# A change to a kernel

A Trainium2 kernel in Tile for eight cores. Each change is traced through the code before it is run; then its result is given, and at the end why.

## The inputs

From the reference program:

~~~python
kernel_name = 'mk_conv_seq_d1_conv_nchw512_r2_243efe'
_drawn_inputs = setup_float32
def setup_float32(seed: int=0):
    np.random.seed(seed)
    _w = jnp.asarray
    def _rec_inputs():
        import jax
        import jax.numpy as jnp
        _gk = jax.random.key(0)
        x = -9.26e-05 + 0.9999 * jax.random.normal(jax.random.fold_in(_gk, 1), (32, 256, 48, 48), jnp.float32)
        return x
    x = _rec_inputs()
    def _L0_conv_setup():
        import jax, jax.numpy as jnp
        import numpy as np
        G = 32
        EPS = 1e-05
        N_ITER = 10
        def isqrt_newton_schulz(A, num_iters):
            B, dim, _ = A.shape
            normA = jnp.linalg.norm(A.reshape(B, -1), axis=1)[:, None, None]
            Y = A / normA
            I = jnp.eye(dim, dtype=A.dtype)[None]
            Z = jnp.broadcast_to(I, A.shape)
            for _ in range(num_iters):
                T = 0.5 * (3.0 * I - Z @ Y)
                Y = Y @ T
                Z = T @ Z
            return Z / jnp.sqrt(normA)
        key = jax.random.key(0)
        kx, kw, kb = jax.random.split(key, 3)
        x = jax.random.normal(kx, (32, 256, 48, 48), dtype=jnp.float32)
        weight1 = jnp.eye(G, dtype=jnp.float32)[None] + 0.01 * jax.random.normal(kw, (1, G, G), dtype=jnp.float32)
        bias1 = 0.01 * jax.random.normal(kb, (1, G, 1), dtype=jnp.float32)
        return {'x': x, 'weight1': weight1, 'bias1': bias1}
    _L0_conv_all = _L0_conv_setup()
    _L0_conv_in = {k: v for k, v in _L0_conv_all.items() if k in ('weight1', 'bias1')}
    del _L0_conv_all
    return {'x': x, 'L0_conv_weight1': _L0_conv_in['weight1'], 'L0_conv_bias1': _L0_conv_in['bias1']}
def setup_float32(seed=0):
    import zlib
    import numpy as np
    out = dict(_drawn_inputs(seed))
    spreads = {}
    factors = {'L0_conv_bias1': 5.583}
    for name, (base, spread) in spreads.items():
        noise = np.random.default_rng([zlib.crc32(name.encode()), seed]).standard_normal(out[name].shape)
        drawn = base * np.exp(spread * noise) if base else spread * noise
        out[name] = jnp.asarray(drawn.astype(out[name].dtype))
    for name, factor in factors.items():
        out[name] = (out[name] * factor).astype(out[name].dtype)
    return out
def setup_inputs():
    return {k: jnp.asarray(v).astype(jnp.bfloat16) for k, v in setup_float32(0).items()}
~~~

## The kernel

This version passes the check below.

~~~python
import ml_dtypes
import numpy as np
import concourse.bass as bass
from concourse import mybir
from concourse.libnrt import PhysicalAddress
from concourse.replica_groups import get_dma_mask_from_physical
BF = mybir.dt.bfloat16
F32 = mybir.dt.float32
ALU = mybir.AluOpType
ACT = mybir.ActivationFunctionType
ENG = mybir.EngineType
G = 32
HW = 48 * 48
NT = 18
NS = 4
M = 8 * HW
EPS = 1e-5
N_ITER = 10
XS = 130
def input_shard_spec():
    return {"x": (("core_a", "core_b", "hbm"), None, None, None)}
def _tables():
    p = np.arange(128)
    same_g = (p[:, None] % G == p[None, :] % G).astype(np.float32)
    same_k = (p[:, None] // G == p[None, :] // G).astype(np.float32)
    eye32 = np.eye(128, 32, dtype=np.float32)
    parts = {
        "negi": -np.eye(128) / M,
        "sel": same_g[:, :G],
        "eye": eye32,
        "neps": -EPS * eye32,
        "one": np.ones((128, 32)),
        "nine": 9.0 * eye32,
        "neg3": -3.0 * eye32,
        "fold": same_g / M,
        "mask": same_k,
    }
    off, cols, o = {}, [], 0
    for k, v in parts.items():
        off[k] = (o, v.shape[1])
        cols.append(v.astype(np.float32))
        o += v.shape[1]
    return np.concatenate(cols, axis=1), off
def kernel(tc, ins, outs):
    nc = tc.nc
    x, w1, b1 = ins["x"], ins["L0_conv_weight1"], ins["L0_conv_bias1"]
    out = outs[0]
    tab_np, off = _tables()
    tab_d = nc.inline_tensor(tab_np, name="tab")
    id_d = nc.inline_tensor(np.eye(128).astype(ml_dtypes.bfloat16), name="ident")
    R = slice(0, 32)
    with (
        tc.sbuf_pool(name="res", bufs=1) as res,
        tc.sbuf_pool(name="wk", bufs=2) as wk,
        tc.psum_pool(name="pb", bufs=4) as pb,
        tc.psum_pool(name="pg", bufs=1) as pg,
        tc.psum_pool(name="ps", bufs=3) as ps,
    ):
        recv = res.tile([128, 28, HW], BF, name="recv")
        X = [[res.tile([128, HW], BF, name=f"x{s}_{h}") for h in range(2)] for s in range(NS)]
        tab = res.tile([128, tab_np.shape[1]], F32, name="tab_sb")
        ident = res.tile([128, 128], BF, name="ident_sb")
        w_sb = res.tile([32, 32], BF, name="w_sb")
        wt_sb = res.tile([32, 32], BF, name="wt_sb")
        u0 = res.tile([32, 32], F32, name="u0")
        u03 = res.tile([32, 32], F32, name="u03")
        b_sb = res.tile([128, 1], BF, name="b_sb")
        bias = res.tile([128, 1], F32, name="bias")
        zero = res.tile([128, 512], BF, name="zero")
        xts = [res.tile([128, 2 * NT, XS], BF, name=f"xt{i}") for i in range(2)]
        def T(name, rows=slice(0, 128)):
            o, n = off[name]
            return tab[rows, o : o + n]
        def load(s, h, lo, hi, eng):
            eng.dma_start(
                out=X[s][h][:, lo:hi], in_=x[s, h * 128 : (h + 1) * 128].rearrange("p a b -> p (a b)")[:, lo:hi]
            )
        def big():
            return pb.tile([128, 512], F32, name="big")
        def warm(n):
            wm = big()
            nc.tensor.matmul(wm[:, 0:n], lhsT=zero[:, 0:128], rhs=zero[:, 0:n], start=True, stop=True)
        def fill(f, n=512):
            for r in range(4):
                c = (r + 1) % 4
                nc.tensor.matmul(
                    f[32 * c : 32 * c + 32, 0:n],
                    lhsT=zero[32 * r : 32 * r + 32, 0:32],
                    rhs=zero[32 * r : 32 * r + 32, 0:n],
                    start=True,
                    stop=True,
                    tile_position=(32 * r, 32 * c),
                )
        def gram(s, cuts, dve):
            xt = xts[s % 2]
            g = pg.tile([128, 129], F32, name="gram")
            n = 0
            def turn(h, a, d, b):
                nc.vector.transpose(
                    xt[:, h * NT + a : h * NT + d, 0:128], X[s][h][:, a * 128 : d * 128].rearrange("p (t c) -> p t c", c=128)
                )
                for lo in range(d, b, 5):
                    hi = min(lo + 5, b)
                    tp = big()[:].bitcast(BF)
                    for t in range(lo, hi):
                        nc.tensor.transpose(tp[:, (t - lo) * 128 : (t - lo + 1) * 128], X[s][h][:, t * 128 : (t + 1) * 128], ident[:])
                    nc.scalar.copy(
                        xt[:, h * NT + lo : h * NT + hi, 0:128], tp[:, 0 : (hi - lo) * 128].rearrange("p (t c) -> p t c", c=128)
                    )
            def mul(h, a, d, b):
                nonlocal n
                for u in range(h * NT + a, h * NT + b):
                    nc.tensor.matmul(g[:], lhsT=xt[:, u, 0:128], rhs=xt[:, u, 0:129], start=(n == 0), stop=(n == 2 * NT - 1))
                    n += 1
            pieces = [(h, a, a + d, b) for (a, b), d in zip(zip(cuts, cuts[1:]), dve) for h in range(2)]
            for i, p in enumerate(pieces):
                turn(*p)
                if i > 1:
                    mul(*pieces[i - 2])
            for p in pieces[-2:]:
                mul(*p)
            return g
        def cov(s, g):
            gs = wk.tile([128, 129], F32, name="gs")
            nc.vector.tensor_copy(gs[:], g[:])
            sc = gs[:, 128:129]
            r_ps = ps.tile([1, 32], F32, name="sm")
            nc.tensor.matmul(r_ps[:], lhsT=sc, rhs=T("sel"), start=True, stop=True)
            c_ps = ps.tile([32, 32], F32, name="sm")
            for k in range(4):
                nc.tensor.matmul(c_ps[:], lhsT=T("negi")[:, 32 * k : 32 * k + 32], rhs=gs[:, 32 * k : 32 * k + 32], start=(k == 0), stop=False)
            rp = wk.tile([1, 32], F32, name="rp")
            nc.scalar.mul(rp[:], r_ps[:], 1.0 / M)
            nc.tensor.matmul(c_ps[:], lhsT=T("eye", R), rhs=T("neps", R), start=False, stop=False)
            nc.tensor.matmul(c_ps[:], lhsT=rp[:], rhs=rp[:], start=False, stop=True)
            return c_ps, sc
        def mean_sum(sc):
            m_ps = ps.tile([128, 1], F32, name="sm")
            nc.tensor.matmul(m_ps[:], lhsT=T("fold"), rhs=sc, start=True, stop=True)
            return m_ps
        def chain(s, c_ps, sc):
            A = wk.tile([32, 32], F32, name="A")
            nc.vector.tensor_scalar(A[:], c_ps[:], -1.0, None, ALU.mult)
            F = None
            if s == 0:
                F = big()
                fill(F)
            aa = ps.tile([32, 32], F32, name="sm")
            nc.tensor.matmul(aa[:], lhsT=A[:], rhs=A[:], start=True, stop=True)
            sq = wk.tile([32, 32], F32, name="sq")
            rs = wk.tile([32, 1], F32, name="rs")
            nc.scalar.activation(sq[:], A[:], ACT.Square, accum_out=rs[:])
            q_ps = ps.tile([32, 1], F32, name="sm")
            nc.tensor.matmul(q_ps[:], lhsT=T("one", R), rhs=rs[:], start=True, stop=True)
            m_ps = mean_sum(sc)
            if s == 0:
                fill(F)
                fill(F)
            A6 = wk.tile([32, 32], F32, name="A6")
            nc.vector.tensor_scalar(A6[:], A[:], 6.0, None, ALU.mult)
            rq = wk.tile([32, 1], F32, name="rq")
            nc.vector.reciprocal(rq[:], q_ps[:])
            rn = wk.tile([32, 1], F32, name="rn")
            nc.scalar.activation(rn[:], rq[:], ACT.Sqrt)
            mc = wk.tile([128, 1], F32, name="mc")
            nc.scalar.mul(mc[:], m_ps[:], -1.0)
            rq4 = wk.tile([32, 1], F32, name="rq4")
            nc.vector.tensor_scalar(rq4[:], rq[:], 0.25, None, ALU.mult)
            W = wk.tile([32, 32], F32, name="W")
            nc.vector.scalar_tensor_tensor(W[:], aa[:], rn[:], A6[:], ALU.mult, ALU.subtract)
            p2 = ps.tile([32, 32], F32, name="sm")
            nc.tensor.matmul(p2[:], lhsT=A[:], rhs=W[:], start=True, stop=True)
            A2 = wk.tile([32, 32], F32, name="A2")
            nc.vector.tensor_scalar(A2[:], A[:], rn[:], 2.25, ALU.mult, ALU.mult)
            if s == 0:
                fill(F)
            cf = wk.tile([32, 1], F32, name="cf")
            nc.scalar.activation(cf[:], rn[:], ACT.Sqrt, scale=0.25**N_ITER)
            u_ps = ps.tile([32, 32], F32, name="sm")
            nc.tensor.matmul(u_ps[:], lhsT=A[:], rhs=u0[:], start=True, stop=True)
            P = wk.tile([32, 32], F32, name="P")
            nc.vector.scalar_tensor_tensor(P[:], p2[:], rq4[:], A2[:], ALU.mult, ALU.add)
            U = wk.tile([32, 32], F32, name="U")
            nc.vector.scalar_tensor_tensor(U[:], u_ps[:], rn[:], u03[:], ALU.mult, ALU.subtract)
            cpos = 0
            if s == 0:
                fill(F)
            for k in range(1, N_ITER - 1):
                last = k == N_ITER - 2
                p1 = ps.tile([32, 32], F32, name="sm")
                nc.tensor.matmul(p1[:], lhsT=P[:], rhs=P[:], start=True, stop=True)
                p2 = ps.tile([32, 32], F32, name="sm")
                nc.tensor.matmul(p2[:], lhsT=T("nine", R), rhs=P[:], start=True, stop=False)
                if s == 0:
                    fill(F)
                W = wk.tile([32, 32], F32, name="W")
                nc.vector.scalar_tensor_tensor(W[:], P[:], -6.0, p1[:], ALU.mult, ALU.add)
                u_ps = ps.tile([32, 32], F32, name="sm")
                nc.tensor.matmul(u_ps[:], lhsT=T("neg3", R), rhs=U[:], start=True, stop=False)
                nc.tensor.matmul(u_ps[:], lhsT=P[:], rhs=U[:], start=False, stop=True)
                nc.tensor.matmul(p2[:], lhsT=P[:], rhs=W[:], start=False, stop=True)
                if s == 0:
                    fill(F)
                U = wk.tile([32, 32], F32, name="U")
                if last:
                    nc.scalar.mul(U[:], u_ps[:], cf[:])
                else:
                    nc.scalar.copy(U[:], u_ps[:])
                    if s == 0 and cpos < 2 * HW:
                        h, lo = divmod(cpos, HW)
                        v = X[0][h][:, lo : lo + HW // 3]
                        nc.scalar.activation(v, v, ACT.Identity, bias=mc[:])
                        cpos += HW // 3
                Pn = wk.tile([32, 32], F32, name="P")
                nc.vector.tensor_scalar(Pn[:], p2[:], 0.25, None, ALU.mult)
                P = Pn
            return P, U, mc
        def apply(s, P, U, mc):
            f_ps = ps.tile([128, 32], F32, name="sm")
            for k in range(4):
                nc.tensor.matmul(f_ps[32 * k : 32 * k + 32, :], lhsT=T("neg3", R), rhs=U[:], start=True, stop=False)
            for k in range(4):
                nc.tensor.matmul(f_ps[32 * k : 32 * k + 32, :], lhsT=P[:], rhs=U[:], start=False, stop=True)
            W = wk.tile([128, 4, 32], BF, name="AT")
            nc.vector.tensor_tensor(
                W[:], f_ps[:].unsqueeze(1).broadcast_to([128, 4, 32]), T("mask").rearrange("p (k g) -> p k g", k=4), ALU.mult
            )
            Wf = W[:].rearrange("p k g -> p (k g)")
            be = bias
            if s:
                mh = wk.tile([128, 2], BF, name="mh")
                nc.scalar.copy(mh[:, 0:1], mc[:])
                nc.vector.tensor_tensor(mh[:, 1:2], mc[:], mh[:, 0:1], ALU.subtract)
                b_ps = ps.tile([128, 1], F32, name="sm")
                nc.tensor.matmul(b_ps[:], lhsT=Wf, rhs=mh[:, 0:1], start=True, stop=False)
                nc.tensor.matmul(b_ps[:], lhsT=Wf, rhs=mh[:, 1:2], start=False, stop=True)
                be = wk.tile([128, 1], F32, name="be")
                nc.vector.tensor_tensor(be[:], bias[:], b_ps[:], ALU.add)
            i = 0
            for h in range(2):
                ed = [0, 256, 512, 1024, 1536, 2048, HW] if s == 0 and h == 0 else [0, 512, 1024, 1536, 2048, HW]
                for lo, hi in zip(ed, ed[1:]):
                    y = big()
                    nc.tensor.matmul(y[:, 0 : hi - lo], lhsT=Wf, rhs=X[s][h][:, lo:hi], start=True, stop=True)
                    dst = X[s][h][:, lo:hi]
                    if i % 2 == 0:
                        nc.scalar.activation(dst, y[:, 0 : hi - lo], ACT.Identity, bias=be[:])
                    else:
                        nc.vector.tensor_scalar(dst, y[:, 0 : hi - lo], be[:], None, ALU.add)
                    i += 1
        cuts0, dve0 = [0, 5, 10, 14, 18], [2, 2, 2, 2]
        with tc.manual_schedule(engines={ENG.PE, ENG.DVE, ENG.Activation, ENG.Pool}):
            nc.vector.memset(zero[:], 0.0)
            for xt in xts:
                nc.gpsimd.memset(xt[:, :, 128:130], 1.0)
            nc.scalar.dma_start(out=ident[:], in_=id_d[:])
            for i, (a, b) in enumerate(zip(cuts0, cuts0[1:])):
                for h in range(2):
                    load(0, h, a * 128, b * 128, nc.scalar if i == 1 else nc.sync)
            nc.scalar.preload_act_table(ACT.Sqrt)
            nc.sync.dma_start(out=w_sb[:], in_=w1[0])
            nc.sync.dma_start(out=tab[:], in_=tab_d[:])
            for k in range(4):
                nc.sync.dma_start(out=b_sb[32 * k : 32 * k + 32], in_=b1[0])
            for s in range(1, NS):
                for h in range(2):
                    load(s, h, 0, HW, nc.sync)
            for _ in range(5):
                warm(512)
            for s in range(NS):
                g = gram(s, cuts0, dve0) if s == 0 else gram(s, [0, 9, 18], [4, 4])
                if s == 0:
                    nc.vector.transpose(wt_sb[:], w_sb[:])
                    nc.vector.tensor_copy(u0[:], wt_sb[:])
                    nc.vector.tensor_scalar(u03[:], u0[:], 3.0, None, ALU.mult)
                    nc.vector.tensor_copy(bias[:], b_sb[:])
                c_ps, sc = cov(s, g)
                P, U, mc = chain(s, c_ps, sc)
                apply(s, P, U, mc)
        groups = [list(range(8))]
        slots = [[recv[:, c * 4 + j] for j in range(4)] for c in range(7)]
        order = [(1, 0), (1, 1), (4, 0), (2, 0), (5, 0), (3, 0), (4, 1), (6, 0), (5, 1), (7, 0), (2, 1), (3, 1), (6, 1), (7, 1)]
        with tc.collective(replica_groups=groups, shared_outs=[recv[:]], sems=42) as cc:
            rsem = [cc.sems[4 * c : 4 * c + 4] for c in range(7)]
            csem = [cc.sems[28 + 2 * c : 30 + 2 * c] for c in range(7)]
            for arm in tc.SwitchCoreId([ENG.Pool, ENG.SP], n=128):
                me = arm.logical % 8
                base = arm.logical - me
                phys = lambda r: _phys(arm, base + r)
                if me == 0:
                    with tc.manual_schedule(engines={ENG.SP, ENG.Pool}):
                        for s in range(NS):
                            for h in range(2):
                                ed = ([0, 256, 1024, HW], [0, 1024, HW])[h] if s == 0 else [0, HW]
                                for lo, hi in zip(ed, ed[1:]):
                                    nc.sync.dma_start(
                                        out=out[s, h * 128 : (h + 1) * 128].rearrange("p a b -> p (a b)")[:, lo:hi],
                                        in_=X[s][h][:, lo:hi],
                                    )
                            for r, h in order:
                                c = r - 1
                                pa_ = phys(r)
                                n_eng = bin(get_dma_mask_from_physical(pa_.phys, arm.pa.phys)).count("1")
                                j = 2 * (s % 2) + h
                                cc.wait_inc(rsem[c][j], n_eng, acquire=[slots[c][j]])
                                nc.sync.dma_start(
                                    out=out[4 * r + s, h * 128 : (h + 1) * 128].rearrange("p a b -> p (a b)"), in_=slots[c][j]
                                )
                                if s < 2 and h == 1:
                                    mask = get_dma_mask_from_physical(arm.pa.phys, pa_.phys)
                                    cc.remote_sem_update(
                                        csem[c][s], pid=pa_.pnc, routing_id=pa_.rid, dma_engine_mask=mask & -mask,
                                        release=[slots[c][j - 1], slots[c][j]],
                                    )
                else:
                    c = me - 1
                    pa_ = phys(0)
                    mask = get_dma_mask_from_physical(arm.pa.phys, pa_.phys)
                    for s in range(NS):
                        if s >= 2:
                            cc.wait_inc(csem[c][s - 2], 1, block_collective=True)
                        for h in range(2):
                            j = 2 * (s % 2) + h
                            cc.remote_dma(
                                slots[c][j], X[s][h][:], remote_sem=rsem[c][j], pid=pa_.pnc, routing_id=pa_.rid, dma_engine_mask=mask
                            )
def _phys(arm, logical):
    from concourse.libnrt import logical_to_physical_core_id
    return PhysicalAddress.from_phys(logical_to_physical_core_id(logical, arm.node_id_4), node_id=arm.node_id_4)
~~~

## The check

Each version is built for the chip and then run in the instruction-level simulator with its race detector on. The run must end, and the outputs must be finite and agree with the reference within bounds. A version can fail by a data race, a semaphore race, a deadlock, NaN or inf, wrong values, a read of memory that it has not written, or a refusal by the build. The simulator fills memory that was never written with NaN and refuses most reads of bytes that still belong to an earlier tile. Tile gives a tile its slot at its first write; tiles of one tag take their slots in the order in which the code first writes them, while other ready work may be reordered; a deadlock over slots is found when the kernel is built. The race detector takes semaphore waits and drains, with what follows from them, as order. Queue order serves between TensorE's matmuls and transposes, except in the row-tile case below; on another engine it does not order a compute instruction's write after an earlier compute instruction's read, whatever the distance. It also counts as data races, when nothing orders them, two engines on one PSUM bank and 32-partition quadrant, reads included; two matmuls from different row tiles of one tiling mode into one bank and quadrant; and two Pool instructions in which different Q7 cores both read or both write the same 16 partitions, the cores being counted from each operand's start partition. A wait on an engine's compute instruction covers its earlier compute instructions. Most reads of SBUF or PSUM bytes last written under another tensor's name are refused, padding included.

## Change 1, to the kernel above

~~~diff
--- before.py
+++ after.py
@@ -22,7 +22,6 @@
 def _tables():
     p = np.arange(128)
     same_g = (p[:, None] % G == p[None, :] % G).astype(np.float32)
-    same_k = (p[:, None] // G == p[None, :] // G).astype(np.float32)
     eye32 = np.eye(128, 32, dtype=np.float32)
     parts = {
         "negi": -np.eye(128) / M,
@@ -33,7 +32,6 @@
         "nine": 9.0 * eye32,
         "neg3": -3.0 * eye32,
         "fold": same_g / M,
-        "mask": same_k,
     }
     off, cols, o = {}, [], 0
     for k, v in parts.items():
@@ -115,6 +113,8 @@
             pieces = [(h, a, a + d, b) for (a, b), d in zip(zip(cuts, cuts[1:]), dve) for h in range(2)]
             for i, p in enumerate(pieces):
                 turn(*p)
+                if s == 0 and i == 0:
+                    warm(256)
                 if i > 1:
                     mul(*pieces[i - 2])
             for p in pieces[-2:]:
@@ -126,21 +126,26 @@
             sc = gs[:, 128:129]
             r_ps = ps.tile([1, 32], F32, name="sm")
             nc.tensor.matmul(r_ps[:], lhsT=sc, rhs=T("sel"), start=True, stop=True)
-            c_ps = ps.tile([32, 32], F32, name="sm")
+            cs = [ps.tile([32, 32], F32, name="sm") for _ in range(2)]
             for k in range(4):
-                nc.tensor.matmul(c_ps[:], lhsT=T("negi")[:, 32 * k : 32 * k + 32], rhs=gs[:, 32 * k : 32 * k + 32], start=(k == 0), stop=False)
+                for c_ps in cs:
+                    nc.tensor.matmul(
+                        c_ps[:], lhsT=T("negi")[:, 32 * k : 32 * k + 32], rhs=gs[:, 32 * k : 32 * k + 32], start=(k == 0), stop=False
+                    )
             rp = wk.tile([1, 32], F32, name="rp")
-            nc.scalar.mul(rp[:], r_ps[:], 1.0 / M)
-            nc.tensor.matmul(c_ps[:], lhsT=T("eye", R), rhs=T("neps", R), start=False, stop=False)
-            nc.tensor.matmul(c_ps[:], lhsT=rp[:], rhs=rp[:], start=False, stop=True)
-            return c_ps, sc
+            nc.vector.tensor_scalar(rp[:], r_ps[:], 1.0 / M, None, ALU.mult)
+            for c_ps in cs:
+                nc.tensor.matmul(c_ps[:], lhsT=T("eye", R), rhs=T("neps", R), start=False, stop=False)
+            for c_ps in cs:
+                nc.tensor.matmul(c_ps[:], lhsT=rp[:], rhs=rp[:], start=False, stop=True)
+            return cs, sc
         def mean_sum(sc):
             m_ps = ps.tile([128, 1], F32, name="sm")
             nc.tensor.matmul(m_ps[:], lhsT=T("fold"), rhs=sc, start=True, stop=True)
             return m_ps
-        def chain(s, c_ps, sc):
+        def chain(s, cs, sc):
             A = wk.tile([32, 32], F32, name="A")
-            nc.vector.tensor_scalar(A[:], c_ps[:], -1.0, None, ALU.mult)
+            nc.vector.tensor_scalar(A[:], cs[0][:], -1.0, None, ALU.mult)
             F = None
             if s == 0:
                 F = big()
@@ -149,7 +154,7 @@
             nc.tensor.matmul(aa[:], lhsT=A[:], rhs=A[:], start=True, stop=True)
             sq = wk.tile([32, 32], F32, name="sq")
             rs = wk.tile([32, 1], F32, name="rs")
-            nc.scalar.activation(sq[:], A[:], ACT.Square, accum_out=rs[:])
+            nc.scalar.activation(sq[:], cs[1][:], ACT.Square, accum_out=rs[:])
             q_ps = ps.tile([32, 1], F32, name="sm")
             nc.tensor.matmul(q_ps[:], lhsT=T("one", R), rhs=rs[:], start=True, stop=True)
             m_ps = mean_sum(sc)
@@ -221,19 +226,20 @@
                 nc.tensor.matmul(f_ps[32 * k : 32 * k + 32, :], lhsT=T("neg3", R), rhs=U[:], start=True, stop=False)
             for k in range(4):
                 nc.tensor.matmul(f_ps[32 * k : 32 * k + 32, :], lhsT=P[:], rhs=U[:], start=False, stop=True)
-            W = wk.tile([128, 4, 32], BF, name="AT")
-            nc.vector.tensor_tensor(
-                W[:], f_ps[:].unsqueeze(1).broadcast_to([128, 4, 32]), T("mask").rearrange("p (k g) -> p k g", k=4), ALU.mult
-            )
-            Wf = W[:].rearrange("p k g -> p (k g)")
+            W = wk.tile([128, 32], BF, name="AT")
+            nc.vector.tensor_copy(W[:], f_ps[:])
+            def mix(dst, src, start=True, stop=True):
+                for k in range(4):
+                    q = slice(32 * k, 32 * k + 32)
+                    nc.tensor.matmul(dst[q], lhsT=W[q, :], rhs=src[q], start=start, stop=stop, tile_position=(32 * k, 32 * k))
             be = bias
             if s:
                 mh = wk.tile([128, 2], BF, name="mh")
                 nc.scalar.copy(mh[:, 0:1], mc[:])
                 nc.vector.tensor_tensor(mh[:, 1:2], mc[:], mh[:, 0:1], ALU.subtract)
                 b_ps = ps.tile([128, 1], F32, name="sm")
-                nc.tensor.matmul(b_ps[:], lhsT=Wf, rhs=mh[:, 0:1], start=True, stop=False)
-                nc.tensor.matmul(b_ps[:], lhsT=Wf, rhs=mh[:, 1:2], start=False, stop=True)
+                mix(b_ps[:], mh[:, 0:1], stop=False)
+                mix(b_ps[:], mh[:, 1:2], start=False)
                 be = wk.tile([128, 1], F32, name="be")
                 nc.vector.tensor_tensor(be[:], bias[:], b_ps[:], ALU.add)
             i = 0
@@ -241,22 +247,22 @@
                 ed = [0, 256, 512, 1024, 1536, 2048, HW] if s == 0 and h == 0 else [0, 512, 1024, 1536, 2048, HW]
                 for lo, hi in zip(ed, ed[1:]):
                     y = big()
-                    nc.tensor.matmul(y[:, 0 : hi - lo], lhsT=Wf, rhs=X[s][h][:, lo:hi], start=True, stop=True)
+                    mix(y[:, 0 : hi - lo], X[s][h][:, lo:hi])
                     dst = X[s][h][:, lo:hi]
                     if i % 2 == 0:
                         nc.scalar.activation(dst, y[:, 0 : hi - lo], ACT.Identity, bias=be[:])
                     else:
                         nc.vector.tensor_scalar(dst, y[:, 0 : hi - lo], be[:], None, ALU.add)
                     i += 1
-        cuts0, dve0 = [0, 5, 10, 14, 18], [2, 2, 2, 2]
+        cuts0, dve0 = [0, 5, 10, 14, 18], [3, 3, 2, 2]
         with tc.manual_schedule(engines={ENG.PE, ENG.DVE, ENG.Activation, ENG.Pool}):
             nc.vector.memset(zero[:], 0.0)
             for xt in xts:
                 nc.gpsimd.memset(xt[:, :, 128:130], 1.0)
             nc.scalar.dma_start(out=ident[:], in_=id_d[:])
-            for i, (a, b) in enumerate(zip(cuts0, cuts0[1:])):
+            for a, b in zip(cuts0, cuts0[1:]):
                 for h in range(2):
-                    load(0, h, a * 128, b * 128, nc.scalar if i == 1 else nc.sync)
+                    load(0, h, a * 128, b * 128, nc.sync)
             nc.scalar.preload_act_table(ACT.Sqrt)
             nc.sync.dma_start(out=w_sb[:], in_=w1[0])
             nc.sync.dma_start(out=tab[:], in_=tab_d[:])
@@ -265,8 +271,9 @@
             for s in range(1, NS):
                 for h in range(2):
                     load(s, h, 0, HW, nc.sync)
-            for _ in range(5):
+            for _ in range(4):
                 warm(512)
+            warm(256)
             for s in range(NS):
                 g = gram(s, cuts0, dve0) if s == 0 else gram(s, [0, 9, 18], [4, 4])
                 if s == 0:
@@ -274,15 +281,16 @@
                     nc.vector.tensor_copy(u0[:], wt_sb[:])
                     nc.vector.tensor_scalar(u03[:], u0[:], 3.0, None, ALU.mult)
                     nc.vector.tensor_copy(bias[:], b_sb[:])
-                c_ps, sc = cov(s, g)
-                P, U, mc = chain(s, c_ps, sc)
+                cs, sc = cov(s, g)
+                P, U, mc = chain(s, cs, sc)
                 apply(s, P, U, mc)
         groups = [list(range(8))]
         slots = [[recv[:, c * 4 + j] for j in range(4)] for c in range(7)]
         order = [(1, 0), (1, 1), (4, 0), (2, 0), (5, 0), (3, 0), (4, 1), (6, 0), (5, 1), (7, 0), (2, 1), (3, 1), (6, 1), (7, 1)]
-        with tc.collective(replica_groups=groups, shared_outs=[recv[:]], sems=42) as cc:
-            rsem = [cc.sems[4 * c : 4 * c + 4] for c in range(7)]
-            csem = [cc.sems[28 + 2 * c : 30 + 2 * c] for c in range(7)]
+        with tc.collective(replica_groups=groups, shared_outs=[recv[:]], sems=28) as cc:
+            first = cc.sems[0:7]
+            rsem = [cc.sems[7 + 2 * c : 9 + 2 * c] for c in range(7)]
+            csem = cc.sems[21:28]
             for arm in tc.SwitchCoreId([ENG.Pool, ENG.SP], n=128):
                 me = arm.logical % 8
                 base = arm.logical - me
@@ -291,26 +299,30 @@
                     with tc.manual_schedule(engines={ENG.SP, ENG.Pool}):
                         for s in range(NS):
                             for h in range(2):
-                                ed = ([0, 256, 1024, HW], [0, 1024, HW])[h] if s == 0 else [0, HW]
+                                ed = ([0, 512, 1024, 1536, HW], [0, 512, 1536, HW])[h] if s == 0 else [0, HW]
                                 for lo, hi in zip(ed, ed[1:]):
                                     nc.sync.dma_start(
                                         out=out[s, h * 128 : (h + 1) * 128].rearrange("p a b -> p (a b)")[:, lo:hi],
                                         in_=X[s][h][:, lo:hi],
                                     )
-                            for r, h in order:
+                            for r, h in order if s == 0 else [(r, 1) for r in (1, 4, 5, 2, 3, 6, 7)]:
                                 c = r - 1
                                 pa_ = phys(r)
                                 n_eng = bin(get_dma_mask_from_physical(pa_.phys, arm.pa.phys)).count("1")
-                                j = 2 * (s % 2) + h
-                                cc.wait_inc(rsem[c][j], n_eng, acquire=[slots[c][j]])
-                                nc.sync.dma_start(
-                                    out=out[4 * r + s, h * 128 : (h + 1) * 128].rearrange("p a b -> p (a b)"), in_=slots[c][j]
-                                )
-                                if s < 2 and h == 1:
+                                sl = slots[c][2 * (s % 2) : 2 * (s % 2) + 2]
+                                if s == 0:
+                                    cc.wait_inc((first[c], rsem[c][0])[h], n_eng, acquire=[sl[h]])
+                                else:
+                                    cc.wait_inc(rsem[c][s % 2], 2 * n_eng, acquire=sl)
+                                for j in range(2) if s else [h]:
+                                    nc.sync.dma_start(
+                                        out=out[4 * r + s, j * 128 : (j + 1) * 128].rearrange("p a b -> p (a b)"), in_=sl[j]
+                                    )
+                                if s in (0, 2) and h == 1:
                                     mask = get_dma_mask_from_physical(arm.pa.phys, pa_.phys)
                                     cc.remote_sem_update(
-                                        csem[c][s], pid=pa_.pnc, routing_id=pa_.rid, dma_engine_mask=mask & -mask,
-                                        release=[slots[c][j - 1], slots[c][j]],
+                                        csem[c], pid=pa_.pnc, routing_id=pa_.rid, dma_engine_mask=mask & -mask,
+                                        release=sl if s == 0 else slots[c],
                                     )
                 else:
                     c = me - 1
@@ -318,11 +330,11 @@
                     mask = get_dma_mask_from_physical(arm.pa.phys, pa_.phys)
                     for s in range(NS):
                         if s >= 2:
-                            cc.wait_inc(csem[c][s - 2], 1, block_collective=True)
+                            cc.wait_inc(csem[c], 1, block_collective=True)
                         for h in range(2):
                             j = 2 * (s % 2) + h
                             cc.remote_dma(
-                                slots[c][j], X[s][h][:], remote_sem=rsem[c][j], pid=pa_.pnc, routing_id=pa_.rid, dma_engine_mask=mask
+                                slots[c][j], X[s][h][:], remote_sem=first[c] if j == s == 0 else rsem[c][s % 2], pid=pa_.pnc, routing_id=pa_.rid, dma_engine_mask=mask
                             )
 def _phys(arm, logical):
     from concourse.libnrt import logical_to_physical_core_id
~~~

### Trace

1. Hunks in order.
- `_tables`: `same_k` and `"mask"` go, so `tab` is 128 columns narrower.
- `gram`: one `warm(256)` after piece 0 at s=0 (tag `big`).
- `cov`: two covariance tiles `cs` (tag `sm`), and `rp` scaled on VectorE.
- `chain`: `A` reads `cs[0]`, the Square reads `cs[1]`.
- `apply`: `AT` becomes [128,32], and `mix` issues four 32x32 tiled matmuls into `b_ps` and `y`.
- `dve0` becomes [3,3,2,2]; all x[0] loads go to `nc.sync`; the opening warms become four of 512 and one of 256.
- Collective: 28 semaphores (`first`, `rsem[c][0..1]`, `csem[c]`), other output cuts, merged waits for s>=1, and a credit after s=0 and s=2.

2. Table. Does anything still read `"mask"`? Its only use was in `apply`, now replaced by `nc.vector.tensor_copy(W[:], f_ps[:])`. `off` is rebuilt from the dictionary and `tab` is sized by `tab_np.shape[1]`, so the remaining names keep consistent offsets.

3. Gram pieces. With cuts [0,5,10,14,18] and [3,3,2,2], the pieces of each half are (0,3,5), (5,8,10), (10,12,14), (14,16,18). VectorE fills blocks a..d and PE plus ScalarE fill d..b, so columns 0..17 of each half are all written. The first `mul` runs u=0..4 with start at n=0; the last ends at n=35 with stop. VectorE's 32x32 block transpose changes which partition block is summed where, but the diagonal 32x32 blocks summed by `negi` and the mod-32 sums by `sel` and `fold` give the same totals. Moving one more block to VectorE keeps the value.

4. Slots of `big` (4 banks). The opening warms use slots 0,1,2,3,0; piece 0's transpose takes 1, the new warm 2, piece 1's transpose 3. Could the unread warm stall the ring? Its only accessor is an earlier TensorE instruction, so its release needs no other engine. Both are full-array matmuls or transposes, for which queue order serves. Piece transposes are read by ScalarE before their slot returns.

5. Slots of `sm` (3 banks). Suspicion: does holding `r_ps`, `cs[0]`, `cs[1]` together deadlock the ring? First writes are r, c0, c1 in slots a, b, c. `aa` needs a, freed by `nc.vector.tensor_scalar(rp[:], r_ps[:], ...)`, which precedes `A` on VectorE. `q_ps` needs b, freed by `A`. `m_ps` needs c, freed by the Square on ScalarE, which depends only on c1. `p2` takes b, freed by `rq`, which stands before the `W` that `p2` consumes. `u_ps` takes a slot freed by `W` or by `mc`.
In the loop, the first `p1` takes the other of these two slots; later tiles wait on readers standing earlier in VectorE or ScalarE order. A middle trip has p1, p2, u read by W, Pn, U. At the end of s>=1 the last three written are u, f, b; the next r, c0, c1 take slots freed by Pn or U, the `AT` copy and `be`. At s=0 the last three are p2, u, f, likewise read. No cycle is formed.

6. `cov` values. Both groups get the four `negi` products, the `eye`/`neps` term and `rp` outer `rp`. Start is true at k=0 only. Can the interleaved starts clear each other? The tiles are separate banks, and the Trainium skill's PSUM page limits a zero region to the bank holding the output. `cs[1]` is -A and its square is that of A, so `rs` is unchanged. VectorE reading c0 and ScalarE reading c1 touch different banks. A PSUM source is legal for both, and `rp` has one PSUM input.

7. `mix` operands. For k=3: `W[96:128,:]`, `src[96:128]`, `dst[96:128]`, position (96,96). Row position equals the operands' start partition and column position the output's start, as the TensorE page requires. Stationary is 32x32, moving at most 512 columns, both bf16, output fp32. The old product was block diagonal: output 32k+g summed f[p,g] x[p] over p in block k. `mix` computes exactly this, so the values agree. All 128 rows of `y` and `b_ps` are written before they are read.

8. `b_ps` accumulation. Four starts land in one bank, then four without start. Does the start of k=1 erase k=0? The zero region is bank by written quadrant, and each k writes only quadrant k. The second round adds within its own quadrant.

9. Row tiles. Inside one `y`, quadrant k is written only by row tile k, so no two row tiles meet in one bank and quadrant. Across tiles of the ring there is a sharper case: `fill(F)` writes quadrant c from row tile (c-1)%4, nobody reads F, and y3 takes F's slot (y0..y2 take the other three). Fill then has row tile 0 in quadrant 1, and `mix` row tile 1 in quadrant 1, where queue order alone does not serve. Is there a wait between them?
The last fill, at k=8, is issued before the `f_ps` matmuls. VectorE's `AT` copy waits on those matmuls, and a wait on an engine's compute instruction covers its earlier compute instructions. The first `mix` waits on `AT`, and every later one sits behind that wait. Fill is therefore complete before any y, including y3.
F's own predecessor in the slot was a transpose read by ScalarE. y4 against y0 uses the same row tile per quadrant with a reader between.

10. Row tiles in `sm`. `b_ps` takes the slot of the last `p2` or `u_ps`, each written by row tile 0 in quadrant 0 and read by Pn or U. `f_ps` writes four quadrants from row tile 0, into a slot whose last tile (`p1`) was read. Whatever wrote quadrants 1..3 there earlier, such as a `b_ps`, had its reader waited on. These close by the readers.

11. In-place X. `dst` is overwritten after reading `y`, which needs all four `mix` results, hence all four reads of X. Output cuts h0 [0,512,1024,1536,2304] and h1 [0,512,1536,2304] cover all columns without overlap.

12. Receive semaphores. `first` is 0..6, `rsem` 7..20, `csem` 21..27, total 28. The sender's `j == s == 0` holds only for s=0,h=0; s=2,h=0 has j=0 but s=2. Increments: s=0 gives first n, rsem0 n; s=1 gives rsem1 2n; s=2 rsem0 2n; s=3 rsem1 2n. Waits: first n, rsem0 n, rsem1 2n, rsem0 2n, rsem1 2n. The counts match if `wait_inc` counts further increments, as the former code's repeated n on one semaphore already required. In `order` each (r,0) precedes (r,1).

13. Can increments of different trips meet one wait? Two halves share rsem1, but 2n needs every engine of both. The s=2 increments of rsem0 follow the credit issued after the s=0,h=1 wait. The s=3 increments of rsem1 follow the second credit, issued after the s=2 wait, later than the s=1 wait. Halves cannot mix with another trip.

14. Credits. `csem[c]` gets +1 after s=0 and +1 after s=2; the sender waits for 1 before s=2 and 1 before s=3. The second credit needs s=2 data, which was sent after the first wait, so they cannot be confused. Slots: s=2 rewrites 0,1 after `release=sl`; s=3 rewrites 2,3 after `release=slots[c]`, which names the output reads of 2,3 as well. No circular wait: s=0 and s=1 need no credit, s=2 needs the s=0 receipt, s=3 the s=2 receipt.

15. Weighing. No value, slot count or semaphore total disagrees. The riskiest new access is y3's `mix` over the unread F from other row tiles; it is closed by the `AT` copy that waits on `f_ps` and is waited on by `mix`. Next is the shared rsem1, closed by the credit at `s in (0, 2)`. Remaining doubt lies in builder checks on shared semaphores that are not printed. The forecast is a pass.

Verdict before the run: it passes the check (chance of passing: 86 in 100).

### Result

The version passed the check.

## Why change 1 passed

A near version failed with a semaphore race:

~~~text
concourse.bass_interp.WorkerRaceCondition: Worker process crashed during simulation: 2 (exit code 1), 3 (exit code 1), 4 (exit code 1), 5 (exit code 1)
Worker 2 raised bass_rust.SemaphoreRace: core 0 (I-1641) increments semaphore 122:collective_21_88 from 1 to 2 and is ordered neither after Pool (I-10417)'s wait for it >= 1 nor after core 0 (I-1605) (incremented it to 1), which that wait counted: on hardware it may land first and be what that wait saw instead.
(The other workers' errors are in this exception's `raised`, and on stderr.)
~~~

From that version to this one:

~~~diff
--- before.py
+++ after.py
@@ -319,8 +319,9 @@
                                         out=out[4 * r + s, j * 128 : (j + 1) * 128].rearrange("p a b -> p (a b)"), in_=sl[j]
                                     )
-                                if s < 2 and h == 1:
+                                if s in (0, 2) and h == 1:
                                     mask = get_dma_mask_from_physical(arm.pa.phys, pa_.phys)
                                     cc.remote_sem_update(
-                                        csem[c], pid=pa_.pnc, routing_id=pa_.rid, dma_engine_mask=mask & -mask, release=sl
+                                        csem[c], pid=pa_.pnc, routing_id=pa_.rid, dma_engine_mask=mask & -mask,
+                                        release=sl if s == 0 else slots[c],
                                     )
                 else:
~~~

The place most likely to break is the credit semaphore. The change folds two credits per sender into one `csem[c]`, and the sender waits with `cc.wait_inc(csem[c], 1, block_collective=True)` before s=2 and again before s=3. Two such increments of one semaphore, waited for one at a time, are safe only if the second is ordered after the first wait or after the increment which that wait counted.

The line that keeps this right is `if s in (0, 2) and h == 1:`. The second credit carries `release=... slots[c]` and is issued for s=2, whose data must first be received: `cc.wait_inc(rsem[c][s % 2], 2 * n_eng, acquire=sl)`. This `wait_inc` executes nothing by itself: the output reads of those slots wait for the count, and the release places the credit after those reads. The s=2 data is sent only after the sender's wait for the first credit, which runs on Pool because of `block_collective=True` and holds the later sends. So the second increment follows the wait that counted the first.

The near version used `if s < 2 and h == 1:`, giving credits after s=0 and s=1. The s=1 data needs no credit, so nothing tied core 0's second increment to the sender's first wait. Its message says this: the increment "from 1 to 2" is ordered neither after Pool's "wait for it >= 1" nor after the increment to 1. The rule is in the message: a remote increment must be ordered after the wait it could otherwise satisfy, or after the increment which that wait counted.

The same chain keeps the s=2 and s=3 increments of `rsem` apart from earlier trips.

On a chip. No chip run of this version is shown, and a pass in the simulator leaves that open.

The trace in hindsight. The forecast was right. Step 14 decided it: "The second credit needs s=2 data, which was sent after the first wait, so they cannot be confused", which is exactly what the near version lacked; step 13 carries the same chain to `rsem`.

The conclusions of steps 5 and 10 hold. The last trip writes p1, p2, u; f then takes p1's slot, and for s>=1 b takes p2's or u's; the last three written are u, f, b. Step 13 names waits where the order comes from the releases: a plain `wait_inc` holds no engine, and `release=slots[c]` is what places the second credit after the reads of both the s=1 and the s=2 data. Its conclusion stands.

Step 12 inferred from the earlier kernel, which passed, that repeated `wait_inc` calls on one semaphore count further increments. The result settles the doubt in step 15 about shared semaphores.

To carry over. When several remote credits are merged onto one semaphore, check that each later increment depends on data sent only after the wait that counted the earlier one, or is otherwise ordered after that wait or after the increments which it counted.
